# A change to a kernel

A Trainium2 kernel in raw Bass. Each change is traced through the code before it is run; then its result is given, and at the end why.

## The inputs

From the reference program:

~~~python
kernel_name = 'mk_perceiver_d1_seqx_r4_138c11'
~~~

The reference program's inputs, by name, type and shape:

~~~text
x: float32 [32, 64, 256]
ctx_1024: float32 [32, 1601, 256]
L0_xattn_Wq: float32 [256, 256]
L0_xattn_bq: float32 [256]
L0_xattn_Wk: float32 [256, 256]
L0_xattn_bk: float32 [256]
L0_xattn_Wv: float32 [256, 256]
L0_xattn_bv: float32 [256]
L0_xattn_Wp: float32 [256, 256]
L0_xattn_bp: float32 [256]
L0_attn_attn_circuit_params: float32 [16, 16]
L0_attn_ffn_circuit_params: float32 [16]
L0_attn_w1: float32 [1024, 16]
L0_attn_b1: float32 [1024]
L0_attn_w2: float32 [256, 1024]
L0_attn_b2: float32 [256]
L0_attn_gamma1: float32 [256]
L0_attn_beta1: float32 [256]
L0_attn_gamma2: float32 [256]
L0_attn_beta2: float32 [256]
L0_ffn_sg: float32 [704, 256]
L0_ffn_su: float32 [704, 256]
L0_ffn_sd: float32 [256, 704]
L0_ffn_rg: float32 [7, 704, 256]
L0_ffn_ru: float32 [7, 704, 256]
L0_ffn_rd: float32 [7, 256, 704]
L0_ffn_wr: float32 [7, 256]
L0_ffn_rb: float32 [7]
~~~

## The kernel

This version passes the check below. Parts that the changes do not touch are left out, as marked.

~~~python
import numpy as np
from contextlib import ExitStack
import concourse.bass as bass
from concourse import mybir
F32 = mybir.dt.float32
F32R = mybir.dt.float32r
ALU = mybir.AluOpType
ACT = mybir.ActivationFunctionType
AX = mybir.AxisListType
P = 128
B, SQ, D = 32, 64, 256
SK = 1601
H, HD = 16, 16
# ... lines 14 to 22 left out
NH = NC * B
# ... lines 24 to 32 left out
HALF = PAIRS // NC
# ... lines 34 to 36 left out
SCALE = float(HD) ** 0.5
EPS = 1e-5
FF = 1024
FC = FF // P
# ... lines 41 to 45 left out
NG = NT // GT
# ... lines 47 to 56 left out
TWO_PI_PARTS = (6.28125, 2.0 * np.pi - 6.28125)
# ... lines 58 to 64 left out
def steps_in(h):
# ... lines 66 to 68 left out
    elif h % 2 == 0:
# ... lines 70 to 73 left out
class Chain:
    def __init__(self, eng, sem):
        self.eng, self.sem, self.n = eng, sem, 0
    def __call__(self, ins):
        self.n += 1
        ins.then_inc(self.sem, 1)
        return self.n
    def wait(self, n=None):
        self.eng.wait_ge(self.sem, self.n if n is None else n)
def attention_and_circuit(nc, ctxT, x, wq, bq, wk, bk, wv, bv, wp, rows, ident, marks, q_scr, x1_scr, x1_mv, x1_by, x1_rs, x1_ex, w1, b1, w2, wr, rb, rows_scr,
                          wgu, wd, tri, counts):
    with ExitStack() as ctx:
        sb = lambda n, s, d=F32: ctx.enter_context(nc.sbuf_tensor(n, s, d))
        ps = lambda n, s: ctx.enter_context(nc.psum_tensor(n, s, F32))
        sem = lambda n: ctx.enter_context(nc.semaphore(n))
        with ExitStack() as circuit:
            sbc = lambda n, s, d=F32: circuit.enter_context(nc.sbuf_tensor(n, s, d))
            psc = lambda n, s: circuit.enter_context(nc.psum_tensor(n, s, F32))
            x1, id_sb, row, w2_sb = sbc("f_x1", [P, NT, D]), sbc("f_id", [P, P]), sbc("f_rows", [P, 6, D]), sbc("f_w2", [P, FC, D])
            q_row, stats, mv = sbc("f_qrow", [P, 2, HD]), sbc("f_st", [P, NT, 6]), sbc("f_mv", [P, NT, 2])
# ... lines 94 to 96 left out
            ffn_row, tri_sb = sbc("f_frow", [P, D]), sbc("f_tri", [P, P])
            u, heads, t, c, a = (sbc(f"f_{n}", [P, NT, D]) for n in ("u", "hd", "t", "c", "a"))
            w1_raw = a[0:3 * HD, 8:12, :].rearrange("p a b -> p (a b)")
            w1_sb = sbc("f_w1", [P, FF], F32R)
            qx, qn, qc, q_heads, qs = (sbc(f"f_{n}", [P, NT, HD]) for n in ("qx", "qn", "qc", "qhd", "qs"))
            qt, qT = sbc("f_qt", [P, NT, 3, HD], F32R), sbc("f_qT", [P, 2, 512], F32R)
# ... lines 103 to 105 left out
            ps_h, ps_f, ps_x, ps_l, ps_q = (psc("f_psh", [P, 2, 512]), psc("f_psf", [P, 2, 512]), psc("f_psx", [P, 2, 512]),
                                            psc("f_psl", [P, 512]), psc("f_psq", [3 * HD, 512]))
# ... lines 108 to 139 left out
        inverse, o_part = sb("a_inv", [32, HALF * 4]), sb("a_op", [P, 2, 4 * SQ])
# ... lines 141 to 143 left out
        ps_s, ps_k0, ps_m, ps_o, ps_k1 = ps("a_pss", [P, HALF, 512]), ps("a_psk", [P, 512]), ps("a_psm", [P, 512]), ps("a_pso", [P, 512]), ps("a_psl", [P, 512])
        step_bank = lambda at: ps_k1 if at % 2 else ps_k0
        x_all_loaded = [sem(f"q_xl{g}") for g in range(3)]
        wq_loaded = sem("q_w_loaded")
        stat_done, aggr_done, rows_var_done, pow_done, norm_done = (
            sem("q_stat"), sem("q_aggr"), sem("q_var"), sem("q_pow"), sem("q_norm"))
        q_rows_filled, q_rows_copied, q_filled, q_ready_all, q_owned = (
            sem("q_tf"), sem("q_tc"), sem("q_qf"), sem("q_qr"), sem("q_qo"))
        q_stored, q_loaded = sem("q_st"), sem("q_ld")
        w_loaded, w_hi_done, ctx0_hi_done, ctx0_split = sem("a_wl"), sem("a_wh"), sem("a_c0"), sem("a_c0s")
        const_loaded, first_loaded, ctx_loaded, x_loaded = sem("a_cl"), sem("a_fl"), sem("a_ctxl"), sem("a_xl")
        w_split, ctx_hi_done, ctx_split, cleared, ticked = sem("a_ws"), sem("a_ch"), sem("a_cs"), sem("a_bz"), sem("a_tk")
        kv_filled, kv_copied = sem("a_kvf"), sem("a_kvc")
        s_filled, max_ready, max_turned, max_reduced, max_spread, bias_ready = (
            sem("a_sf"), sem("a_mr"), sem("a_mt"), sem("a_mre"), sem("a_ms"), sem("a_br"))
        exp_done, extra_ready, sums_ready, sums_spread, turned = sem("a_ed"), sem("a_er"), sem("a_sur"), sem("a_sus"), sem("a_tu")
        o_filled, total_filled, inverse_ready, sums_filled, o_copied, o_scaled, o_ready = (
            sem("a_of"), sem("a_tf"), sem("a_iv"), sem("a_suf"), sem("a_oc"), sem("a_os"), sem("a_or"))
        bv_laid, bv_filled, bp_ready = sem("a_bvl"), sem("a_bvf"), sem("a_bpr")
        y_filled, x1_biased, x1_ready, x1_summed, x1_free = sem("a_yf"), sem("a_xb"), sem("a_x1r"), sem("a_x1s"), sem("a_x1f")
        loaded, by_set, expo_set, zero_stored, stored, dv = sem("f_ld"), sem("f_by"), sem("f_es"), sem("f_zs"), sem("f_st"), sem("f_dv")
        GROUPS = ((0, 2), (2, 2), (4, 4), (8, 4), (12, 2), (14, 2))
        UNITS = NT // 2
        units_to = lambda g: (GROUPS[g][0] + GROUPS[g][1]) // 2
        group_of = [g for g, (_, n) in enumerate(GROUPS) for _ in range(n // 2)]
        x1_loaded = [sem(f"f_xl{g}") for g in range(len(GROUPS))]
        var_done, rstd_done, scale_set, centred = ([sem(f"f_{n}{i}") for i in range(4)] for n in ("vd", "rd", "ss", "ce"))
        rounded, reduced, zeroed, cosines = sem("f_ro"), sem("f_re"), sem("f_hz"), sem("f_co")
        w1_split, q_centred, q_angle, q_cosines, q_ready = sem("f_w1s"), sem("f_qce"), sem("f_qa"), sem("f_qc"), sem("f_qr")
        qt_filled, qt_copied, h_filled, h_copied, f_filled, f_added = sem("f_qf"), sem("f_qtc"), sem("f_hf"), sem("f_hc"), sem("f_ff"), sem("f_fa")
        x2_ready = sem("f_x2")
        xt_filled, xt_copied, l_filled, l_copied = sem("f_xf"), sem("f_xc"), sem("f_lf"), sem("f_lc")
        block = ctx.enter_context(nc.Block())
# ... lines 177 to 189 stand in the diff
            "relu.34 relu.35 relu.36 relu.37 relu.38 relu.39 relu.40 centre2.3 relu.41 relu.42 centre3.2 relu.43 relu.44 relu.45 relu.46 relu.47 centre3.3 "
            "centre2.4 copy_x.1 centre3.4 copy_x.2 copy_x.3 centre2.5 copy_x.4 copy_x.5 copy_x.6 centre3.5 copy_x.7 ")
        PE_ORDER = order(
            "weigh.0 project.0 turn_q.0 expand.0 expand.1 expand.2 expand.3 expand.4 expand.5 expand.6 expand.7 contract.0 turn_q.1 expand.8 "
            "expand.9 expand.10 expand.11 turn_q.2 expand.12 expand.13 expand.14 expand.15 expand.16 expand.17 contract.1 expand.18 expand.19 expand.20 expand.21 "
            "turn_q.3 expand.22 expand.23 expand.24 expand.25 contract.2 expand.26 expand.27 turn_q.4 expand.28 contract.3 expand.29 expand.30 turn_x.0 expand.31 "
            "turn_q.5 expand.32 contract.4 contract.5 expand.33 expand.34 expand.35 expand.36 expand.37 expand.38 expand.39 expand.40 expand.41 expand.42 "
# ... lines 197 to 203 stand in the diff
        flat = lambda z, g: z[:, tiles(g), :].rearrange("p t d -> p (t d)")
# ... lines 205 to 211 stand in the diff
        TWO_PI = float(np.nextafter(np.float32(2.0 * np.pi), np.float32(0.0)))
        tokens = lambda g: slice(g * 512, (g + 1) * 512)
        row_bank = lambda i: (ps_k0[:], ps_m[:], ps_o[:], ps_k1[:])[i % 4]
        @block.sync
        def _(sp):
            def load_ctx(n, k):
                sp.dma_start(raw[:], ctxT[n, :, k, :]).then_inc(ctx_loaded, 16)
            def load_x(i, tiles):
                sp.dma_start(x_sb[:, tiles, :], x[tiles].rearrange("t p d -> p t d")).then_inc(x_all_loaded[i], 16)
            load_x(0, slice(0, GT))
            for dst, src in ((a_id_sb[:], ident), (wq_sb, wq), (bq_sb[:], bq), (mark[:], marks)):
                sp.dma_start(dst, src).then_inc(wq_loaded, 16)
            load_x(1, slice(GT, 2 * GT))
            load_x(2, slice(2 * GT, NT))
            sp.dma_start(w_raw[:, 0], wk).then_inc(w_loaded, 16)
            sp.dma_start(w_raw[:, 1], wv).then_inc(w_loaded, 16)
            sp.dma_start(first_ctx[:, 0], ctxT[0]).then_inc(first_loaded, 16)
            for dst, src in ((bk_sb[:], bk), (bv_sb[:], bv), (wp_sb[:], wp), (bp_sb[:], rows[:, 0])):
                sp.dma_start(dst, src).then_inc(const_loaded, 16)
# ... lines 231 to 237 left out
            def period(h):
                n, k = h // 2, h % 2
                t = h // 4 - 1
                if h % 4 == 0 and t >= 0:
                    sp.wait_ge(x1_free, 16 * t + 1)
                    sp.dma_start(x_t[:], x[t]).then_inc(x_loaded, 16)
                if k == 0 and n + 2 < B:
                    sp.wait_ge(q_owned, 2 * (n + 2))
                    sp.dma_start(q_in[:].rearrange("p m s -> p (m s)"), q_scr[:, n + 2]).then_inc(q_loaded, 16)
                if n + 2 < B:
                    sp.wait_ge(ctx_split, NC * (n + 1) + k)
                    load_ctx(n + 2, k)
                if h % 4 == 1 and t >= 0:
                    sp.wait_ge(x1_summed, 2 * t + 2)
                    sp.dma_start(x1_scr[t], x_t[:]).then_inc(x1_free, 16)
            for h in range(NH - 2):
                period(h)
            sp.wait_ge(kv_filled, STEPS * B)
            for dst, src in ((row[:], rows), (id_sb[:], ident), (b1_sb[:], b1), (w2_sb[:], w2), (wr_sb[:], wr), (rb_sb[:], rb)):
                sp.dma_start(dst, src).then_inc(loaded, 16)
            sp.wait_ge(x1_free, 16 * (NT - 1) + 1)
            sp.dma_start(x_t[:], x[NT - 1]).then_inc(x_loaded, 16)
            sp.dma_start(x1[:, NT - 2, :], x1_scr[NT - 2]).then_inc(x1_loaded[group_of[-1]], 16)
            sp.wait_ge(turned, HALF * (NH - 1))
            sp.wait_ge(sums_ready, HALF * (NH - 1))
            sp.dma_start(w1_raw, w1).then_inc(loaded, 16)
            sp.wait_ge(x1_summed, 2 * NT)
            sp.dma_start(x1[:, NT - 1, :], x_t[:]).then_inc(x1_loaded[group_of[-1]], 16)
            sp.wait_ge(o_filled, 2 * B)
            for dst, src in ahead:
                sp.dma_start(dst, src).then_inc(stored, 16)
            sp.wait_ge(zeroed, HEADS_ZERO)
            sp.dma_start(rows_scr[0:P, :], heads[:, NT - 1, :]).then_inc(zero_stored, 16)
            for g in range(len(GROUPS)):
                sp.wait_ge(centred[3], g + 1)
                t0, n = GROUPS[g]
                for k in range(TOPK):
                    r0 = (1 + k * NT + t0) * P
                    sp.dma_start(rows_scr[r0:r0 + n * P, :].rearrange("(t p) d -> p t d", p=P), a[:, tiles(g), :]).then_inc(stored, 16)
            sp.wait_ge(stored, 16 * (len(ahead) + TOPK * len(GROUPS)))
        @block.gpsimd
        def _(pool):
            def ctx_high(n, k, src):
                nc.gpsimd.tensor_tensor(out=tick[:], in0=tick[:], in1=tick[:], op=ALU.mult).then_inc(ticked, 1)
                nc.gpsimd.tensor_copy(c_hi[:, n % 2, k], src).then_inc(ctx_hi_done, 1)
            def ctx_low(n, k, src):
                pool.wait_ge(ctx_hi_done, NC * (n - 1) + k + 1)
                for q in range(QK):
                    cols = slice(q * W, (q + 1) * W)
                    last = nc.gpsimd.tensor_tensor(out=c_lo[:, n % 2, k, cols], in0=src[:, cols], in1=c_hi[:, n % 2, k, cols].bitcast(F32), op=ALU.subtract)
                last.then_inc(ctx_split, 1)
            def own_queries(n):
# ... lines 290 to 296 left out
                for e in range(2):
                    nc.gpsimd.tensor_scalar(q_own[:, n % 2, :, e, :], rows_of, mark[:, e:e + 1], None, ALU.mult).then_inc(q_owned, 1)
            def less_extra(h, i):
# ... lines 300 to 304 left out
                if at > 0:
                    pool.wait_ge(sums_ready, at)
                nc.gpsimd.tensor_scalar(extra[:], probs[:, ring_slot(at), :, KG - 1], mark[:, EXTRA], None, ALU.mult).then_inc(extra_ready, 1)
                pool.wait_ge(extra_ready, at + 1)
                nc.gpsimd.tensor_tensor(out=sums[:, h % 2, :, 2 * e + r], in0=esum[:, h % 2, :, 2 * e + r], in1=extra[:], op=ALU.subtract).then_inc(sums_ready, 1)
            def spread_sums(h):
# ... lines 311 to 313 left out
                nc.gpsimd.tensor_tensor(out=sums_in[:].rearrange("p j q b -> p (j q) b"),
                                        in0=inverse[:].unsqueeze(2).to_broadcast([32, 4 * HALF, 32]),
                                        in1=mark[0:32, DIAG].unsqueeze(1).to_broadcast([32, 4 * HALF, 32]), op=ALU.mult).then_inc(sums_spread, 1)
            def gather(h):
                n, m = h // 2, h % 2
                b = n % 2
                pool.wait_ge(o_copied, h + 1)
                nc.gpsimd.tensor_tensor(out=o_part[:, h % 2, 0:P], in0=o_part[:, h % 2, 0:P], in1=o_part[:, h % 2, P:2 * P], op=ALU.mult).then_inc(o_scaled, 1)
                pool.wait_ge(o_scaled, h + 1)
                if h % 4 == 0 and h > 0:
                    pool.wait_ge(y_filled, h // 4)
                nc.gpsimd.tensor_tensor(out=oT[:, m, SQ * b:SQ * (b + 1)], in0=o_part[:, h % 2, 0:SQ], in1=o_part[:, h % 2, SQ:2 * SQ], op=ALU.add).then_inc(o_ready, 1)
# ... lines 326 to 345 left out
            def period(h):
                n, k = h // 2, h % 2
                if h > 1:
                    gather(h - 2)
# ... lines 350 to 368 left out
            nc.gpsimd.memset(x1_ex[:], -0.5).then_inc(expo_set, 1)
            def angles_by(n, span):
                pool.wait_ge(x1_summed, 2 * span.stop)
                nc.gpsimd.tensor_scalar(x1_by[:, 1, span], x1_mv[:, span, 0], -1.0 / (2.0 * np.pi), None, ALU.mult).then_inc(by_set, 1)
                nc.gpsimd.tensor_scalar(x1_rs[:, span], x1_mv[:, span, 1], EPS, None, ALU.add).then_inc(by_set, 1)
                pool.wait_ge(expo_set, 1)
                pool.wait_ge(by_set, 6 * n + 2)
                nc.gpsimd.tensor_tensor(out=x1_rs[:, span], in0=x1_rs[:, span], in1=x1_ex[:, span], op=ALU.pow).then_inc(by_set, 1)
                pool.wait_ge(by_set, 6 * n + 3)
                nc.gpsimd.tensor_scalar(x1_by[:, 0, span], x1_rs[:, span], 1.0 / (2.0 * np.pi), None, ALU.mult).then_inc(by_set, 1)
                nc.gpsimd.tensor_tensor(out=x1_by[:, 1, span], in0=x1_by[:, 1, span], in1=x1_rs[:, span], op=ALU.mult).then_inc(by_set, 1)
                pool.wait_ge(by_set, 6 * n + 5)
                nc.gpsimd.tensor_scalar(x1_by[:, 1, span], x1_by[:, 1, span], 0.25, None, ALU.add).then_inc(by_set, 1)
# ... lines 382 to 389 left out
            gather(NH - 4)
# ... lines 391 to 393 left out
            nc.gpsimd.memset(expo[:], -0.5).then_inc(expo_set, 1)
            for i in range(0, NT // 2, 4):
                nc.gpsimd.memset(heads[:, i:i + 4, :], 0.0).then_inc(zeroed, 1)
            spread_sums(NH - 3)
            less_extra(NH - 2, 2)
            for i in range(NT // 2, NT, 4):
                nc.gpsimd.memset(heads[:, i:i + 4, :], 0.0).then_inc(zeroed, 1)
            less_extra(NH - 2, 3)
            gather(NH - 3)
            less_extra(NH - 1, 0)
            pool.wait_ge(by_set, 6)
            pool.wait_ge(x1_loaded[group_of[KNOWN_IN // 2]], 16)
            pool.wait_ge(centred[0], KNOWN_IN // 2)
            for i in range(KNOWN_IN, NT - 2):
                last = nc.gpsimd.tensor_scalar(u[:, i, :], x1[:, i, :], x1_by[:, 0, i:i + 1], x1_by[:, 1, i:i + 1], ALU.mult, ALU.add)
            last.then_inc(centred[0], 1)
            less_extra(NH - 1, 1)
            spread_sums(NH - 2)
            pool.wait_ge(s_filled, HALF * HALF * NH)
            pool.wait_ge(o_filled, NC * (B - 1))
            pool.wait_ge(turned, HALF * (NH - 1))
            nc.gpsimd.memset(c[:].rearrange("p t (h d) -> p (t h) d", d=HD)[:, :, 0], 0.0).then_inc(zeroed, 1)
            less_extra(NH - 1, 2)
            less_extra(NH - 1, 3)
            gather(NH - 2)
# ... lines 419 to 429 stand in the diff
                nc.gpsimd.tensor_copy(w1_sb[0:3 * HD, :], w1_raw).then_inc(w1_split, 1)
                pool.wait_ge(w1_split, 1)
                nc.gpsimd.tensor_tensor(out=w1_sb[2 * HD:3 * HD, :], in0=w1_raw[2 * HD:, :], in1=w1_sb[2 * HD:3 * HD, :].bitcast(F32), op=ALU.subtract).then_inc(w1_split, 1)
                pool.wait_ge(w1_split, 2)
            pool.wait_ge(expo_set, 2)
# ... lines 435 to 440 stand in the diff
                    continue
                n = int(stage[-1])
                pool.wait_ge(var_done[n], g + 1)
                nc.gpsimd.tensor_tensor(out=rstd[:, tiles(g)], in0=vare[:, tiles(g)], in1=expo[:, tiles(g)], op=ALU.pow).then_inc(rstd_done[n], 1)
        @block.scalar
        def _(act):
            def exponentials(h, i, some=range(HALF)):
                at = HALF * h + i
                e, r = quads(h)[i]
                act.wait_ge(bias_ready, h + 1)
                for j in some:
                    z = probs[:, ring_slot(at), j, 0:KG]
                    at_bias = HALF * i + j
                    nc.scalar.activation(z, z, ACT.Exp, bias=bias[:, h % 2, at_bias:at_bias + 1], scale=-1.0,
                                         accum_out=esum[:, h % 2, j, 2 * e + r:2 * e + r + 1]).then_inc(exp_done, 1)
            def copy_bias(h):
# ... lines 457 to 495 left out
            def angles(i):
                if i == 0 or i == UNITS - 1:
                    act.wait_ge(by_set, 6 if i == 0 else 12)
# ... lines 499 to 553 left out
            act.wait_ge(expo_set, 1)
            act.wait_ge(kv_filled, STEPS * B)
            def centre(g, n, out, src):
# ... lines 557 to 559 left out
                cols = slice(HD if n == 1 and g < Q_FIRST else 0, D)
                for i in each(g):
                    last = nc.scalar.activation(out[:, i, cols], src[:, i, cols], ACT.Identity, bias=shift[:, i:i + 1], scale=rstd[:, i:i + 1])
                last.then_inc(centred[n], 1)
            for stage, g in ACT_ORDER:
# ... lines 565 to 567 left out
                elif stage == "table":
                    nc.scalar.activation(first_sin[:], x1_ex[:, 0:1], ACT.Sin)
                elif stage == "centre_q":
                    act.wait_ge(scale_set[1], g + 1)
                    for i in each(g):
                        last = nc.scalar.activation(a[:, i, 0:HD], t[:, i, 0:HD], ACT.Identity, bias=shift[:, i:i + 1], scale=rstd[:, i:i + 1])
                    last.then_inc(q_centred, 1)
                elif stage == "angle":
                    angles(units_to(g) - 1)
                elif stage == "cos":
                    act.wait_ge(reduced, units_to(g))
                    act.wait_ge(zeroed, C_ZERO)
                    if NT - 1 in each(g):
                        act.wait_ge(zero_stored, 16)
                    nc.scalar.activation(by_head(heads, g)[:, :, 0], by_head(t, g)[:, :, 0], ACT.Sin, scale=-TWO_PI)
                    nc.scalar.activation(by_head(c, g)[:, :, 1:HD], by_head(t, g)[:, :, 1:HD], ACT.Sin, scale=-TWO_PI).then_inc(cosines, 1)
                elif stage == "centre1":
                    centre(g, 1, a, t)
                elif stage == "q_cos":
                    act.wait_ge(q_angle, g + 1)
                    act.wait_ge(zeroed, QC_ZERO)
                    nc.scalar.activation(q_heads[:, tiles(g), 0], qn[:, tiles(g), 0], ACT.Sin, scale=-TWO_PI)
                    nc.scalar.activation(qc[:, tiles(g), 1:HD], qn[:, tiles(g), 1:HD], ACT.Sin, scale=-TWO_PI).then_inc(q_cosines, 1)
                elif stage == "exp_table":
                    nc.scalar.activation(first_exp[:], x1_ex[:, 0:1], ACT.Exp)
                elif stage == "copy_q":
# ... lines 594 to 597 left out
                    act.wait_ge(zeroed, QT_ZERO)
                    nc.scalar.copy(qT[0:3 * HD, g % 2, 0:n * P], ps_q[:, 0:n * P]).then_inc(qt_copied, 1)
                elif stage == "relu":
# ... lines 601 to 610 left out
                elif stage == "centre2":
                    centre(g, 2, a, c)
                elif stage == "centre3":
                    centre(g, 3, a, x1)
                elif stage == "copy_x":
# ... lines 616 to 620 left out
        def _(dve):
            def take_scores(h, i):
                at = HALF * h + i
                if at >= RING:
                    dve.wait_ge(sums_ready, at - RING + 1)
                    dve.wait_ge(turned, at - RING + 1)
                elif at == 0:
                    dve.wait_ge(ctx_split, NC)
                for j in range(HALF):
                    at_max = HALF * i + j
                    dve.wait_ge(s_filled, HALF * at + j + 1)
                    nc.vector.tensor_scalar(probs[:, ring_slot(at), j, 0:KG], ps_s[:, j, 0:KG], -SCALE, None,
                                            ALU.mult, ALU.min, accum_out=nmax[:, h % 2, at_max:at_max + 1]).then_inc(max_ready, 1)
# ... lines 634 to 645 left out
            def invert(h):
# ... lines 647 to 649 left out
                nc.vector.reciprocal(inverse[:], ps_s[0:32, 0, W:W + 4 * HALF]).then_inc(inverse_ready, 1)
            def residual(t):
# ... lines 652 to 668 left out
            def normalise_rows(g):
                dve.wait_ge(pow_done, g + 1)
                for t in range(GT * g, GT * (g + 1)):
                    nc.vector.tensor_scalar(x_sb[:, t, :], x_sb[:, t, :], rows_mv[:, t, 0:1], rows_rstd[:, t:t + 1],
                                            ALU.subtract, ALU.mult).then_inc(norm_done, 1)
# ... lines 674 to 700 left out
                nc.vector.tensor_copy(oT[:, m, :], bv_sb[:, m:m + 1].to_broadcast([P, P])).then_inc(bv_laid, 1)
            dve.wait_ge(bv_filled, 1)
            nc.vector.tensor_tensor(bp_sb[:], ps_o[:, D:2 * D], bp_sb[:], ALU.add).then_inc(bp_ready, 1)
            def period(h):
                for i in range(HALF):
                    taken = (h + 1, i + 1) if i < HALF - 1 else (h + 2, 0)
                    if i == 2 and h > 0:
                        if h + 1 < NH:
                            dve.wait_ge(s_filled, HALF * (HALF * (h + 1) + 3) + 1)
                        invert(h - 1)
                    if taken[0] < NH:
                        take_scores(*taken)
                    if h >= 0:
                        turn(h, i)
                    if i == 1 and h % 4 == 1 and h > 4:
                        residual(h // 4 - 1)
# ... lines 717 to 731 stand in the diff
                ch.wait()
            def sums(g, n, src):
                for i in each(g):
                    ch(nc.vector.bn_stats(out=stats[:, i, :], in_=src[:, i, :]))
                ch.wait()
                for i in each(g):
                    ch(nc.vector.bn_aggr(out=mv[:, i, :], in_=stats[:, i, :]))
                ch.wait()
                nc.vector.tensor_scalar(vare[:, tiles(g)], mv[:, tiles(g), 1], EPS, None, ALU.add).then_inc(var_done[n], 1)
            def shift_of(g, n):
                dve.wait_ge(rstd_done[n], g + 1)
                nc.vector.scalar_tensor_tensor(out=shift[:, tiles(g)], in0=mv[:, tiles(g), 0], scalar=-1.0, in1=rstd[:, tiles(g)],
                                               op0=ALU.mult, op1=ALU.mult).then_inc(scale_set[n], 1)
            def many(z, g, width=D):
                return z.unsqueeze(1).to_broadcast([P, GROUPS[g][1], width])
            for stage, g in DVE_ORDER:
                f = lambda z: flat(z, g)
                if stage == "inverse":
                    invert(NH - 1)
                elif stage == "last_rows":
                    residual(NT - 1)
                elif stage == "turns":
                    round_turns(g)
                    leave_turns(g)
                elif stage == "round":
# ... lines 757 to 769 stand in the diff
                elif stage == "residual":
                    v(nc.vector.scalar_tensor_tensor(out=f(t), in0=f(u), scalar=2.0 * np.pi, in1=f(t), op0=ALU.mult, op1=ALU.add))
                    sums(g, 1, t)
                elif stage in ("scale1", "scale2", "scale3"):
                    shift_of(g, int(stage[-1]))
                elif stage == "q_angles":
                    z = lambda y: y[:, tiles(g), :]
                    if g < Q_FIRST:
                        dve.wait_ge(q_centred, g + 1)
                    else:
                        dve.wait_ge(centred[1], g + 1)
                    v(nc.vector.tensor_tensor(z(qx), a[:, tiles(g), 0:HD], many(q_row[:, 0, :], g, HD), ALU.mult))
                    v(nc.vector.tensor_tensor(z(qx), z(qx), many(q_row[:, 1, :], g, HD), ALU.add))
                    v(nc.vector.tensor_scalar(f(qn), f(qx), ROUND, None, ALU.add))
                    nc.vector.scalar_tensor_tensor(out=f(qn), in0=f(qn), scalar=ROUND, in1=f(qx), op0=ALU.subtract, op1=ALU.subtract).then_inc(q_angle, 1)
                elif stage == "affine":
                    dve.wait_ge(centred[1], g + 1)
                    v(nc.vector.tensor_tensor(t[:, tiles(g), :], a[:, tiles(g), :], many(row[:, G1, :], g), ALU.mult))
                    affine_done[g] = ch(nc.vector.tensor_tensor(t[:, tiles(g), :], t[:, tiles(g), :], many(ffn_row[:], g), ALU.add))
                elif stage == "circuit":
                    n = GROUPS[g][1]
                    dve.wait_ge(q_cosines, g + 1)
                    v(nc.vector.tensor_tensor_scan(f(qs), f(qc), f(q_heads), 0.0, ALU.mult, ALU.add))
                    v(nc.vector.tensor_copy(qt[:, tiles(g), 0:3:2, :], qs[:, tiles(g), :].unsqueeze(2).to_broadcast([P, n, 2, HD])))
                    nc.vector.tensor_tensor(qt[:, tiles(g), 1, :], qs[:, tiles(g), :], qt[:, tiles(g), 0, :].bitcast(F32), ALU.subtract).then_inc(q_ready, 1)
                elif stage == "add":
                    ch.wait(affine_done[group_of[g]])
# ... lines 797 to 799 left out
                elif stage == "sums":
                    dve.wait_ge(f_added, units_to(g))
                    sums(g, 2, c)
                elif stage == "second":
                    dve.wait_ge(centred[2], g + 1)
                    z = lambda y: y[:, tiles(g), :]
                    v(nc.vector.tensor_tensor(z(a), z(a), many(row[:, G2, :], g), ALU.mult))
                    v(nc.vector.tensor_tensor(z(a), z(a), many(row[:, B2, :], g), ALU.add))
# ... lines 808 to 814 left out
        def _(pe):
# ... lines 816 to 877 left out
            def total(h):
                pe.wait_ge(sums_ready, HALF * (h + 1))
# ... lines 880 to 882 left out
            def spread(h):
                pe.wait_ge(sums_spread, h + 1)
                for j in range(HALF):
                    mm = nc.tensor.matmul(ps_o[32 * j:32 * j + 32, P:2 * P], mark[0:32, ONES], sums_in[:, j].rearrange("p q b -> p (q b)"), start=True, stop=True)
                mm.then_inc(sums_filled, 1)
# ... lines 888 to 932 left out
            def period(h):
# ... lines 934 to 954 left out
                for z in steps[2]:
                    step(*z)
                if h + 1 < NH:
                    spread_max(h + 1)
                if h + 2 < NH:
                    scores(h + 2, 1)
                if h > 0:
                    spread(h - 1)
                for z in steps[3]:
                    step(*z)
            for h in range(-1, NH):
                period(h)
            def idle_work(n):
                for _ in range(n):
                    nc.tensor.matmul(ps_f[:, 1, 0:D], id_sb[:], w2_sb[:, 0, :], start=True, stop=True)
            for stage, g in PE_ORDER:
# ... lines 971 to 979 stand in the diff
                    t0, n = GROUPS[g]
                    if g == 0:
                        pe.wait_ge(loaded, 16 * 7)
                    pe.wait_ge(q_ready, g + 1)
                    if g > 0:
                        pe.wait_ge(qt_copied, g)
                    for j in range(n):
                        mm = nc.tensor.transpose(ps_q[:, j * P:(j + 1) * P], qt[:, t0 + j].rearrange("p s d -> p (s d)").bitcast(F32), id_sb[:])
                    mm.then_inc(qt_filled, 1)
                elif stage == "expand":
                    i, j, g = g, g % FC, g // FC
                    t0, n = GROUPS[g]
                    if g == 0:
                        idle_work(1)
                    if j == 0:
                        pe.wait_ge(w1_split, 2)
                        pe.wait_ge(qt_copied, g + 1)
                    if i >= 2:
                        pe.wait_ge(h_copied, i - 1)
                    nc.tensor.matmul(ps_h[:, i % 2, 0:n * P], w1_sb[:, j * P:(j + 1) * P], qT[:, g % 2, 0:n * P], start=True, stop=True).then_inc(h_filled, 1)
                elif stage == "contract":
                    at = group_of[g]
                    if g % 2 == 0 or group_of[g - 1] != at:
# ... lines 1003 to 1011 left out
                elif stage == "turn_x":
# ... lines 1013 to 1022 left out
                elif stage == "logits":
# ... lines 1024 to 1030 left out
def experts(nc, out_stored, rows_scr, ys_scr, wgu, wd, acc, id_sb, gu_raw, d_raw, tri_sb, cnt_sb, lg, out):
    with ExitStack() as ctx:
        sb = lambda n, s, d=F32: ctx.enter_context(nc.sbuf_tensor(n, s, d))
        ps = lambda n, s: ctx.enter_context(nc.psum_tensor(n, s, F32))
        sem = lambda n: ctx.enter_context(nc.semaphore(n))
# ... lines 1036 to 1067 left out
        gu_loaded, d_loaded, rows_loaded, rows_gathered = ([sem(f"e_{n}{s}") for s in range(2)] for n in ("gl", "dl", "rl", "rg"))
        dv, exp_in, exp_done, taken_ready, ranks_filled, ranks_read, ids_ready, ticked = (
            sem("e_dv"), sem("e_ei"), sem("e_ed"), sem("e_tr"), sem("e_rf"), sem("e_rr"), sem("e_ir"), sem("e_tk"))
        high_hot, high_values, low_hot_ready, value_ready, table_filled, table_split, table_ready = (
            sem("e_hh1"), sem("e_hv"), sem("e_lh"), sem("e_vr"), sem("e_tf"), sem("e_ts"), sem("e_tbr"))
        gu_hi_done, gu_split, d_hi_done, d_split = sem("e_gh"), sem("e_gs"), sem("e_dh"), sem("e_ds")
        x_filled, x_hi_done, x_split = sem("e_xf"), sem("e_xh"), sem("e_xs")
        gu_filled, silu_done, h_done, h_hi_done, h_split = sem("e_gf"), sem("e_sd"), sem("e_hd"), sem("e_hh"), sem("e_hs")
        y_filled, y_copied, y_added = sem("e_yf"), sem("e_yc"), sem("e_ya")
        y_stored = [sem(f"e_ys{s}") for s in range(2)]
        fetched_loaded, half_combined, combined, stored = [sem(f"e_ga{q}") for q in range(NG)], sem("e_hc"), sem("e_co"), out_stored
# ... lines 1079 to 1094 left out
        def _(sp):
# ... lines 1096 to 1133 left out
            for q in range(NG):
                sp.wait_ge(combined, GT * (q + 1))
                sp.wait_ge(y_added, GT * (q + 1) // BJ)
                sp.dma_start(out[GT * q:GT * (q + 1)].rearrange("t p d -> p t d"), acc[:, GT * q:GT * (q + 1), :]).then_inc(stored, 16)
            sp.wait_ge(stored, 16 * NG)
        @block.gpsimd
        def _(pool):
            def split_d(w, s, nth):
# ... lines 1142 to 1145 left out
                nc.gpsimd.tensor_tensor(out=tick[:], in0=tick[:], in1=tick[:], op=ALU.mult).then_inc(ticked, 1)
# ... lines 1147 to 1166 left out
            nc.gpsimd.tensor_tensor(out=values[:, :, 0:SLOTS], in0=values[:, :, SLOTS:].bitcast(F32),
                                    in1=iota[:, 1:1 + KT2].unsqueeze(2).to_broadcast([P, KT2, SLOTS]), op=ALU.mult).then_inc(high_values, 1)
# ... lines 1169 to 1181 left out
        def _(dve):
            ch = Chain(dve, dv)
            def v(ins):
                ch(ins)
                ch.wait()
# ... lines 1187 to 1195 left out
            def gate(b, s, c):
# ... lines 1197 to 1200 left out
                nc.vector.tensor_tensor(hidden(s, c), up, silu[0:P if c < EC - 1 else REST, c % 2, :], ALU.mult).then_inc(h_done, 1)
# ... lines 1202 to 1208 left out
            def combine(t):
                dve.wait_ge(fetched_loaded[t // GT], 16 * TOPK)
                for k in range(TOPK):
                    ins = nc.vector.scalar_tensor_tensor(out=acc[:, t, :], in0=fetched[:, t, k, :], scalar=wgt[:, k, t:t + 1],
                                                         in1=acc[:, t, :], op0=ALU.mult, op1=ALU.add)
# ... lines 1214 to 1218 left out
            def choose(k):
                v(nc.vector.tensor_reduce(best[:, k], pr[:], AX.X, ALU.max))
                v(nc.vector.tensor_tensor(hit[:], pr[:], bt(best[:, k]), ALU.is_equal))
                v(nc.vector.tensor_tensor(hit[:], hit[:], falling.unsqueeze(1).to_broadcast([P, NT, E]), ALU.mult))
                v(nc.vector.tensor_reduce(tiny[:], hit[:], AX.X, ALU.max))
                v(nc.vector.tensor_tensor(top[:, k], hit[:], bt(tiny[:]), ALU.is_equal))
            def logits():
                v(nc.vector.tensor_reduce(tiny[:], lg[:], AX.X, ALU.max))
                nc.vector.tensor_tensor(pr[:], lg[:], bt(tiny[:]), ALU.subtract).then_inc(exp_in, 1)
                ch(nc.vector.memset(one_sb[:], 1.0))
                v(nc.vector.memset(again[:], 1.0))
                ch(nc.vector.memset(again[:, :, 0], 0.0))
            def route():
# ... lines 1232 to 1234 left out
                v(nc.vector.tensor_tensor(pr[:], pr[:], bt(tiny[:]), ALU.mult))
                choose(0)
                v(nc.vector.scalar_tensor_tensor(out=pr[:], in0=top[:, 0], scalar=-2.0, in1=pr[:], op0=ALU.mult, op1=ALU.add))
                choose(1)
                nc.vector.tensor_tensor(taken[:].rearrange("p e t -> p t e"), top[:, 0], top[:, 1], ALU.add).then_inc(taken_ready, 1)
            def weights():
                v(nc.vector.tensor_tensor(tiny[:], best[:, 0], best[:, 1], ALU.add))
                v(nc.vector.reciprocal(tiny[:], tiny[:]))
                v(nc.vector.tensor_tensor(wgt[:], best[:], tiny[:].unsqueeze(1).to_broadcast([P, TOPK, NT]), ALU.mult))
            def plan_blocks():
                dve.wait_ge(ranks_filled, 1)
                before, counts = (ps_y[:, 0, i * D:i * D + NT * E].rearrange("p (e t) -> p e t", e=E) for i in range(2))
                v(nc.vector.tensor_tensor_scan(going[:].rearrange("p e t -> p (e t)"), again[:].rearrange("p e t -> p (e t)"),
                                               ps_y[:, 0, D:D + NT * E], 0.0, ALU.mult, ALU.add))
                v(nc.vector.tensor_tensor(ranks[:], going[:], counts, ALU.subtract))
                nc.vector.tensor_tensor(ranks[:], before, ranks[:], ALU.add).then_inc(ranks_read, 1)
                v(nc.vector.tensor_scalar(nblk[:], going[:, :, NT - 1], 1.0 / BR, (BR - 1.0) / BR - 0.5 + 0.5 / BR, ALU.mult, ALU.add))
                v(nc.vector.tensor_scalar(nblk[:], nblk[:], ROUND, None, ALU.add))
                v(nc.vector.tensor_scalar(nblk[:], nblk[:], ROUND, None, ALU.subtract))
                v(nc.vector.tensor_tensor_scan(last_blk[:], one_sb[:, 0:E], nblk[:], 0.0, ALU.mult, ALU.add))
                ch(nc.vector.tensor_tensor(first_blk[:], last_blk[:], nblk[:], ALU.subtract))
                v(nc.vector.tensor_tensor(past[:], last_blk[:].unsqueeze(1).to_broadcast([P, NBLK, E]),
                                          iota[:, 0:NBLK].unsqueeze(2).to_broadcast([P, NBLK, E]), ALU.is_le))
                ch(nc.vector.memset(idf[:, NBLK:NBLK + 1], 0.0))
# ... lines 1259 to 1261 left out
            def plan_places():
                dve.wait_ge(ranks_read, 1)
                v(nc.vector.tensor_scalar(first_blk[:], first_blk[:], float(BR), None, ALU.mult))
                v(nc.vector.tensor_tensor(place[:], ranks[:].rearrange("p e t -> p t e"), first_blk[:].unsqueeze(1).to_broadcast([P, NT, E]), ALU.add))
                v(nc.vector.tensor_tensor(mine[:].rearrange("p k t e -> p k (t e)"), top[:].rearrange("p k t e -> p k (t e)"),
                                          place[:].rearrange("p t e -> p (t e)").unsqueeze(1).to_broadcast([P, TOPK, NT * E]), ALU.mult))
                v(nc.vector.tensor_reduce(pos[:].rearrange("p k t -> p (k t)"), mine[:].rearrange("p k t e -> p (k t) e"), AX.X, ALU.add))
                v(nc.vector.tensor_scalar(high[:], pos[:], 1.0 / P, 0.5 / P - 0.5, ALU.mult, ALU.add))
                v(nc.vector.tensor_scalar(high[:], high[:], ROUND, None, ALU.add))
                v(nc.vector.tensor_scalar(high[:], high[:], ROUND, None, ALU.subtract))
                ch(nc.vector.scalar_tensor_tensor(out=low[:], in0=high[:], scalar=-float(P), in1=pos[:], op0=ALU.mult, op1=ALU.add))
                nc.vector.tensor_tensor(values[:, :, SLOTS:], iota[:, 0:SLOTS].unsqueeze(1).to_broadcast([P, KT2, SLOTS]),
                                        high[:].rearrange("p k t -> p (k t)").unsqueeze(2).to_broadcast([P, KT2, SLOTS]), ALU.is_equal).then_inc(high_hot, 1)
            def low_ones(z):
                c = slice(z * KT2 // 4, (z + 1) * KT2 // 4)
                if z == 0:
                    ch.wait()
                nc.vector.tensor_tensor(low_hot[:, c, :], iota.unsqueeze(1).to_broadcast([P, KT2 // 4, P]),
                                        low[:].rearrange("p k t -> p (k t)")[:, c].unsqueeze(2).to_broadcast([P, KT2 // 4, P]), ALU.is_equal).then_inc(low_hot_ready, 1)
            def read_table():
                dve.wait_ge(table_split, 1)
                v(nc.vector.scalar_tensor_tensor(out=rowf[:], in0=ps_x[:, 1, 0:SLOTS], scalar=float(P), in1=table_b[:], op0=ALU.mult, op1=ALU.add))
                v(nc.vector.tensor_scalar(spare[:], rowf[:], 0.5, None, ALU.is_lt))
                v(nc.vector.tensor_tensor(spare[:], spare[:], dump, ALU.mult))
# ... lines 1286 to 1294 left out
            def body(it):
                for s in range(2):
# ... lines 1297 to 1303 left out
                    elif b == TABLE_BLOCK + 1:
                        weights()
                    elif b == 1:
# ... lines 1307 to 1311 left out
                    elif b == 1:
# ... lines 1313 to 1319 left out
                    elif b == 1:
# ... lines 1321 to 1412 left out
        def _(pe):
# ... lines 1414 to 1445 left out
            def down(b, s):
# ... lines 1447 to 1449 left out
                elif shared(b - 2):
# ... lines 1451 to 1454 left out
                for j in range(BJ):
                    for c in range(EC):
                        if j == 0:
                            pe.wait_ge(h_split, EC * b + c + 1)
                        out, rows = ps_y[:, s, j * D:(j + 1) * D], slice(j * P, (j + 1) * P)
                        if c < EC - 1:
                            three(out, [z[:, s, c, rows] for z in (h_hi, h_lo)], [z[:, w, c, :] for z in (d_hi, d_lo)], c == 0, False)
                        else:
                            nc.tensor.matmul(out, h_hi[:, s, c, rows], d_lo[:, w, c, :], start=False, stop=False)
                            mm = nc.tensor.matmul(out, h_hi[:, s, c, rows], d_hi[:, w, c, :], start=False, stop=True)
# ... lines 1465 to 1498 left out
def build(nc, ins, out):
# ... lines 1500 to 1503 left out
    with nc.semaphore("out_stored") as out_stored, nc.sbuf_tensor("x1_mv", [P, NT, 2], F32) as x1_mv, nc.sbuf_tensor("x1_by", [P, 2, NT], F32) as x1_by, \
         nc.sbuf_tensor("x1_rs", [P, NT], F32) as x1_rs, nc.sbuf_tensor("x1_ex", [P, NT], F32) as x1_ex:
        kept = attention_and_circuit(nc, ins["ctxT"], ins["x"], ins["wq"], ins["bq"], ins["wk"], ins["bk"], ins["wv"], ins["bv"], ins["wp"],
                              ins["rows"], ins["ident"], ins["marks"], scratch("q_scr", [P, B, NC * SQ]), x1_scr, x1_mv, x1_by, x1_rs, x1_ex, ins["w1"], ins["b1"], ins["w2"], ins["wr"], ins["rb"],
                              rows_scr, ins["wgu"], ins["wd"], ins["tri"], ins["counts"])
        experts(nc, out_stored, rows_scr, ys_scr, ins["wgu"], ins["wd"], *kept, out)
def kernel(**inputs):
    import concourse.bacc as bacc
    from concourse.bass_utils import run_bass_kernel_spmd as run
    a = {k: np.asarray(v) for k, v in inputs.items()}
    chunked = lambda m: np.ascontiguousarray(m.reshape(m.shape[0] // P, P, -1).transpose(1, 0, 2))
    wide = lambda r: np.broadcast_to(r, (P,) + r.shape)
    ctx = a["ctx_1024"]
    ctx = np.concatenate([ctx[:, :SK - 1].reshape(B, QK, KG - 1, D), np.broadcast_to(ctx[:, None, SK - 1:], (B, QK, 1, D))], axis=2)
    ctx = np.pad(ctx, ((0, 0), (0, 0), (0, W - KG), (0, 0))).reshape(B, QK, KT, 32, D).transpose(0, 2, 1, 3, 4).reshape(B, SKP, D)
    at = np.arange(P)
    pad = EC * P - EI
    def gate_up(g, u):
        cut = EI - EI % P
        g, u = (np.concatenate([s[None], r]).transpose(0, 2, 1) for s, r in (g, u))
        whole = np.stack([z[:, :, :cut].reshape(NEXP, D, -1, P) for z in (g, u)], axis=3).reshape(NEXP, D, -1)
        w = np.concatenate([whole, g[:, :, cut:], u[:, :, cut:]], axis=2)
        return w.reshape(NEXP, NC, P, 2 * EI).transpose(0, 2, 1, 3)
    wd = np.concatenate([a["L0_ffn_sd"][None], a["L0_ffn_rd"]]).transpose(0, 2, 1)
    wd = np.concatenate([wd, wd[:, EI - pad:]], axis=1).reshape(NEXP, EC, P, D).transpose(0, 2, 1, 3)
    data = {
# ... lines 1530 to 1535 left out
        "rows": wide(np.stack([a["L0_xattn_bp"], a["L0_attn_gamma1"], a["L0_attn_beta1"], a["L0_attn_b2"],
                               a["L0_attn_gamma2"], a["L0_attn_beta2"]])),
        "w1": np.tile(a["L0_attn_w1"].T, (3, 1)), "b1": a["L0_attn_b1"].reshape(FC, P).T, "w2": chunked(a["L0_attn_w2"].T),
        "wr": chunked(a["L0_ffn_wr"].T), "rb": wide(a["L0_ffn_rb"]),
        "wgu": gate_up((a["L0_ffn_sg"], a["L0_ffn_rg"]), (a["L0_ffn_su"], a["L0_ffn_ru"])), "wd": wd,
        "tri": np.triu(np.ones((P, P), np.float32), 1),
        "counts": np.concatenate([wide(np.arange(P, dtype=np.float32)), np.arange(P, dtype=np.float32)[:, None],
                                  PLACES + P * np.arange(SLOTS, dtype=np.float32) + np.arange(P, dtype=np.float32)[:, None],
                                  wide(E + 1 - np.arange(E, dtype=np.float32))], axis=1),
        "ident": np.eye(P, dtype=np.float32),
        "marks": np.concatenate([(at // HD % 2)[:, None] == np.arange(2), (at % 32)[:, None] == np.arange(32), (at >= 32)[:, None],
                                 ((at % 32 < 16) | (at == 16))[:, None], np.ones((P, 32))], axis=1).astype(np.float32),
# ... lines 1548 to 1550 left out
    for name in data:
        data[name] = np.ascontiguousarray(data[name])
# ... lines 1553 to 1557 left out
~~~

## The check

Each version is built for the chip and then run in the instruction-level simulator with its race detector on. The run must end, and the outputs must be finite and agree with the reference within bounds. A version can fail by a data race, a semaphore race, a deadlock, NaN or inf, wrong values, a read of memory that it has not written, or a refusal by the build. The simulator fills memory that was never written with NaN and refuses most reads of bytes that still belong to an earlier tile.

## Change 1, to the kernel above

~~~diff
--- before.py
+++ after.py
@@ -177,13 +177,13 @@
         G1, B1, FB, G2, B2 = 1, 2, 3, 4, 5
         order = lambda text: [(s, int(i)) for s, i in (z.split(".") for z in text.split())]
         DVE_ORDER = order(
-            "inverse.0 rows.0 scan.0 residual.0 turns.3 scan.1 scale1.0 q_angles.0 residual.1 turns.4 circuit.0 turns.5 scan.2 turns.6 residual.2 last_rows.0 scale1.1 scale1.2 affine.0 "
+            "inverse.0 scan.0 residual.0 turns.3 scale1.0 scan.1 q_angles.0 residual.1 circuit.0 turns.4 turns.5 scan.2 turns.6 residual.2 last_rows.0 scale1.1 scale1.2 affine.0 "
             "q_angles.1 scan.3 circuit.1 q_angles.2 scan.4 circuit.2 residual.3 residual.4 add.0 scale1.3 sums.0 scale1.4 round.5 reduce.5 q_angles.3 q_angles.4 "
             "scan.5 circuit.3 residual.5 scale2.0 affine.1 affine.2 circuit.4 add.1 affine.3 affine.4 add.2 scale1.5 second.0 q_angles.5 sums.1 circuit.5 scale3.0 "
             "affine.5 add.3 sums.2 scale2.1 second.1 scale2.2 add.4 scale3.1 second.2 add.5 sums.3 scale3.2 scale2.3 second.3 add.6 sums.4 scale3.3 scale2.4 "
             "second.4 add.7 scale3.4 sums.5 scale2.5 second.5 scale3.5 ")
         ACT_ORDER = order(
-            "table.0 cos.0 cos.1 out.0 cos.2 centre_q.0 centre1.0 q_cos.0 cos.3 copy_q.0 cos.4 relu.0 relu.1 relu.2 relu.3 relu.4 relu.5 relu.6 "
+            "table.0 cos.0 cos.1 centre_q.0 out.0 q_cos.0 centre1.0 cos.2 cos.3 copy_q.0 cos.4 relu.0 relu.1 relu.2 relu.3 relu.4 relu.5 relu.6 "
             "relu.7 centre_q.1 centre1.1 centre1.2 q_cos.1 angle.5 copy_q.1 q_cos.2 relu.8 relu.9 relu.10 relu.11 copy_q.2 relu.12 relu.13 relu.14 relu.15 relu.16 "
             "relu.17 centre1.3 centre1.4 cos.5 q_cos.3 relu.18 relu.19 relu.20 relu.21 copy_q.3 relu.22 relu.23 relu.24 relu.25 q_cos.4 centre2.0 relu.26 relu.27 "
             "relu.28 copy_q.4 centre1.5 q_cos.5 exp_table.0 centre3.0 relu.29 relu.30 relu.31 copy_q.5 relu.32 copy_x.0 centre2.1 centre2.2 centre3.1 relu.33 "
@@ -197,7 +197,7 @@
             "contract.6 expand.43 expand.44 expand.45 expand.46 expand.47 logits.0 contract.7 turn_x.1 turn_x.2 logits.1 turn_x.3 logits.2 turn_x.4 logits.3 "
             "turn_x.5 turn_x.6 logits.4 logits.5 logits.6 turn_x.7 logits.7 ")
         POOL_ORDER = order(
-            "pow1.0 w1.0 pow1.1 pow1.2 by.0 pow1.3 pow1.4 pow2.0 pow1.5 pow3.0 pow2.1 pow2.2 pow3.1 pow3.2 pow2.3 pow3.3 pow2.4 pow3.4 pow2.5 pow3.5 ")
+            "pow1.0 w1.0 out.0 pow1.1 pow1.2 by.0 pow1.3 pow1.4 pow2.0 pow1.5 pow3.0 pow2.1 pow2.2 pow3.1 pow3.2 pow2.3 pow3.3 pow2.4 pow3.4 pow2.5 pow3.5 ")
         tiles = lambda g: slice(GROUPS[g][0], sum(GROUPS[g]))
         each = lambda g: range(GROUPS[g][0], sum(GROUPS[g]))
         unit = lambda i: slice(2 * i, 2 * i + 2)
@@ -205,7 +205,7 @@
         by_head = lambda z, g: z[:, tiles(g), :].rearrange("p t (h d) -> p (t h) d", d=HD)
         CONSTS = 4
         Q_FIRST = 2
-        HEADS_ZERO, C_ZERO, W1_ZERO, QHEADS_ZERO, QC_ZERO, QT_ZERO = 4, 5, 6, 7, 8, 9
+        HEADS_ZERO, C_ZERO, QHEADS_ZERO, QC_ZERO, QT_ZERO, W1_ZERO = 4, 5, 6, 7, 8, 9
         ANGLES_IN = {(NH - 3, 1): (0,), (NH - 3, 2): (1, 2), (NH - 3, 3): (3,), (NH - 2, 1): (4,), (NH - 2, 2): (5,)}
         TURNS_IN = {0: (0,), 1: (1,), 2: (2,), 3: ()}
         KNOWN_IN = 12
@@ -419,11 +419,10 @@
             add_bias(NT - 1)
             spread_sums(NH - 1)
             pool.wait_ge(turned, HALF * NH)
-            nc.gpsimd.memset(w1_sb[:].bitcast(F32), 0.0).then_inc(zeroed, 1)
             nc.gpsimd.memset(q_heads[:], 0.0).then_inc(zeroed, 1)
             nc.gpsimd.memset(qc[:, :, 0], 0.0).then_inc(zeroed, 1)
             nc.gpsimd.memset(qT[:].bitcast(F32), 0.0).then_inc(zeroed, 1)
-            gather(NH - 1)
+            nc.gpsimd.memset(w1_sb[:].bitcast(F32), 0.0).then_inc(zeroed, 1)
             def split_w1():
                 pool.wait_ge(loaded, 16 * 7)
                 pool.wait_ge(zeroed, W1_ZERO)
@@ -435,6 +434,9 @@
             for stage, g in POOL_ORDER:
                 if stage == "w1":
                     split_w1()
+                    continue
+                if stage == "out":
+                    gather(NH - 1)
                     continue
                 if stage == "by":
                     angles_by(1, slice(NT - 2, NT))
@@ -717,15 +719,22 @@
                     if i == 2 and h + 1 < NH:
                         reduce_max(h + 1)
                     if h == NH - 1:
+                        if i == 1:
+                            rows_of_circuit()
                         for z in TURNS_IN[i]:
                             if z == 0:
                                 dve.wait_ge(s_filled, HALF * HALF * NH)
                             round_turns(z)
                             leave_turns(z)
+            ch = Chain(dve, dv)
+            def rows_of_circuit():
+                dve.wait_ge(loaded, 16 * 6)
+                ch(nc.vector.tensor_tensor(ffn_row[:], row[:, B1, :], row[:, FB, :], ALU.add))
+                ch(nc.vector.tensor_scalar(q_row[:, 0, :], row[:, G1, 0:HD], 1.0 / (2.0 * np.pi), None, ALU.mult))
+                ch(nc.vector.tensor_scalar(q_row[:, 1, :], row[:, B1, 0:HD], 1.0 / (2.0 * np.pi), 0.25, ALU.mult, ALU.add))
             take_scores(0, 0)
             for h in range(-1, NH):
                 period(h)
-            ch = Chain(dve, dv)
             affine_done = {}
             def v(ins):
                 ch(ins)
@@ -757,13 +766,6 @@
                     round_turns(units_to(g) - 1)
                 elif stage == "reduce":
                     leave_turns(units_to(g) - 1)
-                elif stage == "rows":
-                    dve.wait_ge(loaded, 16 * 7)
-                    dve.wait_ge(sums_ready, HALF * NH)
-                    ch(nc.vector.tensor_tensor(ffn_row[:], row[:, B1, :], row[:, FB, :], ALU.add))
-                    ch(nc.vector.tensor_scalar(q_row[:, 0, :], row[:, G1, 0:HD], 1.0 / (2.0 * np.pi), None, ALU.mult))
-                    ch(nc.vector.tensor_scalar(q_row[:, 1, :], row[:, B1, 0:HD], 1.0 / (2.0 * np.pi), 0.25, ALU.mult, ALU.add))
-                    ch.wait()
                 elif stage == "scan":
                     dve.wait_ge(cosines, g + 1)
                     v(nc.vector.tensor_tensor_scan(f(t), f(c), f(heads), 0.0, ALU.mult, ALU.add))
@@ -971,9 +973,9 @@
                 if stage == "weigh":
                     total(NH - 1)
                     weigh(NH - 1)
+                    spread(NH - 1)
                     pe.wait_ge(loaded, 16 * 7)
-                    idle_work(6)
-                    spread(NH - 1)
+                    idle_work(3)
                 elif stage == "project":
                     project_out(NT - 1)
                 elif stage == "turn_q":
~~~

### Trace

1. The diff, hunk by hunk.
 - DVE_ORDER drops `rows.0`, moves `scale1.0` before `scan.1` and moves `circuit.0` before `turns.4`.
 - ACT_ORDER moves `centre_q.0` before `out.0`, and moves `cos.2` after `q_cos.0` and `centre1.0`.
 - POOL_ORDER gains `out.0` after `w1.0`.
 - The `zeroed` constants are renumbered: QHEADS 6, QC 7, QT 8, W1 9.
 - Pool memsets: `w1_sb` goes last and `gather(NH - 1)` leaves that place. A new `out` stage calls it.
 - DVE: `rows_of_circuit()` runs in `period(NH - 1)` at i == 1, with `dve.wait_ge(loaded, 16 * 6)`. `ch` is made earlier.
 - The DVE `rows` stage is removed, together with its waits `loaded >= 112` and `sums_ready >= HALF * NH` and its `ch.wait()`.
 - PE: `spread(NH - 1)` moves before the `loaded` wait, and idle matmuls go from 6 to 3.

2. Zero counts. The `heads` memsets run over range(0, 8, 4) and range(8, 16, 4), giving `zeroed` = 4. Then `c` makes 5, `q_heads` 6, `qc` 7, `qT` 8 and `w1_sb` 9. `cos` waits for C_ZERO = 5, `q_cos` for QC_ZERO = 7 (covering q_heads at 6), `copy_q` for 8 and `split_w1` for 9. All match.

3. Does Pool deadlock? `pow1.0` waits `var_done[1] >= 1`, which DVE gives in `residual.0` after `scan.0`. That scan waits `cosines >= 1` from ACT `cos.0`. ACT `cos.0` needs `reduced` at 1, from TURNS_IN in the last period. None of these needs `gather(NH - 1)`.

4. Does ACT reach `out.0`? Before it stands `centre_q.0`, waiting `scale_set[1] >= 1`. DVE gives that in `scale1.0`, after `rstd_done[1] >= 1` from Pool `pow1.0`. DVE before `scale1.0` has inverse, scan.0, residual.0 and turns.3, none of which shows a need for the last output rows. `cos.1` needs `reduced >= 2`, supplied by TURNS_IN[1]. ACT then runs `out.0`, and Pool's gather waits `o_copied >= NH` after it. The chain ends.

5. DVE `circuit.0` waits `q_cosines >= 1`. ACT `q_cos.0` follows `out.0` and waits `q_angle >= 1`, set by `q_angles.0` before `circuit.0`. `scan.2` needs `cos.2`, which waits `reduced >= 4`, and `turns.3` is already issued. `last_rows` needs PE `project.0`, which needs the gather. Within POOL_ORDER, Pool before the gather needs only `pow1.0`, `loaded`, `zeroed` and its own split. No cycle on the printed lines. The body of `out` on ACT is left out.

6. PE. `total(63)` waits for all `sums_ready`, and `inverse.0` then lets Pool's `spread_sums(63)` run. `spread(63)` waits `sums_spread >= 64`, which Pool gives before POOL_ORDER. It writes ps_o[:, 128:256] with start=True. The Trainium skill's PSUM page says first_mm clears bits and leaves data, and `weigh` has by then issued its matmuls in PE program order. Its columns 0:128 keep their sums. Idle work still writes ps_f[:, 1], after `total(63)`, as before. Nothing new is met there.

7. Names and readers. `ch = Chain(dve, dv)` now stands before `period` runs. The three row operations bring `dv` to 3. With `ch.wait()` gone, is `q_row` safe in `q_angles.0`? `scan.0` runs `v(...)`, which waits `dv >= 4`, and the DVE queue is FIFO, so all three row writes are complete before the readers. `affine_done` holds counts from the same chain. This one is closed.

8. The removed `sums_ready >= 256` wait. It may have protected bytes under `ffn_row` or `q_row` shared with attention buffers. The attention allocations (108 to 139) are left out, so the overlap cannot be formed and no fault is claimed from it.

9. The new wait, `loaded >= 96`. Who increments `loaded`? SP issues six DMAs (row, id, b1, w2, wr, rb), each with `.then_inc(loaded, 16)`, after `kv_filled`. Later comes a seventh: `sp.dma_start(w1_raw, w1).then_inc(loaded, 16)`. Total 112. The other printed waits on `loaded` (PE, Pool and the removed DVE one) ask for all 16 * 7, which no subset can meet. The new one asks for six of seven.

10. Is the seventh DMA held until the first six land? Between them SP waits `x1_free`, then `turned >= HALF * (NH - 1)` and `sums_ready >= HALF * (NH - 1)`. With NH = 64 and HALF = 4 both are 252. No SP wait names `loaded`. `x1_free` belongs to the x1_scr store, a different DMA. The compute counts do not depend on the six constants either.

11. Is the seventh held until after the DVE wait? `turned` reaches 252 once the four turns of h = 62 are done. `sums_ready` reaches 252 with `less_extra(NH - 2, 3)`. DVE reaches `rows_of_circuit()` at h = 63, i = 1, after two further `turn` calls. Nothing from DVE after its `loaded` wait is needed by SP to issue w1, so w1 can be in flight while DVE waits for 96.

12. Can its increments stand in for an earlier one's? Six landed gives 96. Five landed plus w1's 16 also gives 96, as do partial counts: on HWDGE, unused engines' increments are posted at once and the rest as each engine lands. The Trainium skill's DMA page states that completion is not FIFO per issuing engine, and that two DMAs in flight on one semaphore can satisfy a wait before the earlier one has landed. Same SP queue therefore gives no order. The large w2 load or `row` itself may be the one outstanding while w1 fills the count.

13. Consequence: the wait can be met by different increments. `row[:, B1, :]` and `row[:, FB, :]` then have no guaranteed order after the row load. In practice the loads have probably landed by then, so values may be right; a detector of ambiguous increments would still object, and does not need bad timing to do so.

14. Weighing. The order changes and zero counts close. The unordered seventh increment on `loaded` against the six-DMA wait is structural and holds on every schedule. The same pair could also be reported as a data race on `row`, but the semaphore is the cause and would be met at the wait. The unseen overlap of step 8 is only possible. The forecast is a semaphore race at `dve.wait_ge(loaded, 16 * 6)`.

Verdict before the run: it fails with a semaphore race (chance of passing: 17 in 100).

### Result

The version failed with a semaphore race.

~~~text
SemaphoreRace: DVE (I-10286) waits for semaphore $158 f_ld >= 96, which can be met by SP (I-319) (incremented it to 16), SP (I-320) (incremented it to 32), SP (I-321) (incremented it to 48), SP (I-322) (incremented it to 64), SP (I-323) (incremented it to 80), SP (I-324) (incremented it to 96) and also by SP (I-320) (incremented it to 32), SP (I-321) (incremented it to 48), SP (I-322) (incremented it to 64), SP (I-323) (incremented it to 80), SP (I-324) (incremented it to 96), SP (I-330) (incremented it to 112): on hardware the wait may pass after either.
~~~

## Trying a fix

Step 12 found this: SP (I-319) to SP (I-324) are the six constant loads, and SP (I-330), which reaches 112, is the w1 load. Without I-319, the other five plus I-330 still meet `f_ld >= 96`. SP must see 96 before issuing w1.

~~~diff
--- before.py
+++ after.py
@@ -261,4 +261,5 @@
             sp.wait_ge(turned, HALF * (NH - 1))
             sp.wait_ge(sums_ready, HALF * (NH - 1))
+            sp.wait_ge(loaded, 16 * 6)
             sp.dma_start(w1_raw, w1).then_inc(loaded, 16)
             sp.wait_ge(x1_summed, 2 * NT)
~~~

The w1 increments now follow all six counted loads, so only those six can meet 96; the waits for 112 still need all seven. The six loads are already issued before the new wait and need nothing after it, so it adds no cycle. The remaining risk is a data race that the first fault hid: `ffn_row` and `q_row` are written before `sums_ready` reaches 256, and their placement is left out. Chance of passing: 77 in 100.

The patched version passed the check.

The run confirms that the added SP wait clears the semaphore race and shows no deadlock, and the data race feared in the forecast did not appear; the patched version was not run on a chip. The patch cures the fault and keeps the change whole. It gives up only the freedom of SP to issue the w1 load, and the DMAs that follow it on SP, before the six constant loads have landed. The printed waits on `loaded` show no other partial total.

## Why change 1 failed

For a wait for at least a count, an uncounted increment is safe when it is ordered after the increments that the wait counted, or after the wait itself; here it was ordered after neither. The Trainium skill's DMA page gives the ground: completion is not FIFO per issuing engine, and DMAs in flight on one semaphore can fill each other's count. Before the change, every printed wait on `loaded` asked for `16 * 7`, the full total. A chip could read `row` before it has landed; this was not run on a chip.

The trace in hindsight. The forecast was right. Steps 9 to 12 decided it, and their numbers recount: 96, 112 and 252. Step 2's counts hold. Step 7's `dv >= 4` holds too: `round_turns` and `leave_turns` are left out, but the kernel before the change called them, and `invert`, before `ch` was made, so they cannot add to the chain. Steps 4, 5, 6 and 8 rested in part on left-out lines, step 6 on the body of `weigh`. Step 8's overlap stays unseen, but the patched version passed with the DVE wait for `sums_ready >= HALF * NH` still gone.

To carry over. When a wait is lowered from a semaphore's full DMA total to a part of it, check that every increment outside that part is ordered after the increments that the wait counts, or after the wait itself. Otherwise make the issuing engine wait for that part first, or give the subset its own semaphore.
